# A change to a kernel

A Trainium2 kernel in raw Bass. Each change is traced through the code before it is run; then its result is given, and at the end why.

## The inputs

The reference program's inputs, by name, type and shape:

~~~text
x: float32 [2, 1024, 2048]
ctx_4096: float32 [2, 2048, 2048]
g_xattn: float32 [1]
g_ffn: float32 [1]
L0_xattn_x1_scale: float32 [1]
L0_xattn_x1_zp: float32 [1]
L0_xattn_x2_scale: float32 [1]
L0_xattn_x2_zp: float32 [1]
L0_ffn_U: float32 [2048, 512]
L0_ffn_S: float32 [512]
L0_ffn_V: float32 [2048, 512]
~~~

## The kernel

This version passes the check below. Parts that the changes do not touch are left out, as marked.

~~~python
import concourse.bass as bass
from concourse import mybir
from contextlib import ExitStack
def gated_block_program(nc, x, ctx_in, params, U_t, S, V, out):
    f32, bf16, f16 = mybir.dt.float32, mybir.dt.bfloat16, mybir.dt.float16
    i32, u8 = mybir.dt.int32, mybir.dt.uint8
    ALU, ACT, AX = mybir.AluOpType, mybir.ActivationFunctionType, mybir.AxisListType
    P = 128
    NB, SEQ, D = x.shape
    RANK = V.shape[1]
    KT = D // P
    RT = RANK // P
    W = 512
    HW = 1024
    NQ = D // W
    TB = SEQ // P
    NT = NB * TB
    CK = 2
    CQ = KT // CK
    CB = NQ * CQ
    R = 4
    G = 3
    NST = 10
    NU8 = 8
    EPS = 1e-5
    MAGIC = 1.5 * 2.0 ** 23
    XS = 2.0 ** 9
    WS = 2.0 ** 14
    HS = 2.0 ** -15
    x_rows = x.rearrange("b s d -> (b s) d")
    out_rows = out.rearrange("b s d -> (b s) d")
    ctx_k = ctx_in.rearrange("b (k p) n -> b p k n", p=P)
    V_k = V.rearrange("(k p) r -> p k r", p=P)
    U_r = U_t.rearrange("(r p) o -> p r o", p=P)
    es = ExitStack()
    with es:
        def sb(name, shape, dt):
            return es.enter_context(nc.sbuf_tensor(name, shape, dt))
        def sem(name):
            return es.enter_context(nc.semaphore(name))
        q2 = sb("q2", [P, NQ, KT, W], bf16)
        v_hl = sb("v_hl", [P, KT, 2, W], f16)
        u_hl = sb("u_hl", [P, NQ, RT, 2, W], f16)
        ring = sb("ring", [P, R, D], f32)
        corr = sb("corr", [P, D], f32)
        qn = sb("qn", [P, D], bf16)
        qT = sb("qT", [P, 2, KT, P], bf16)
        xn = sb("xn", [P, HW], f32)
        xs = sb("xs", [P, 2, 2, HW], f16)
        xT = sb("xT", [P, 2, 2, KT // 2, P], f16)
        hbuf = sb("hbuf", [P, 2, 2 * RT, P], f16)
        stage = sb("stage", [P, 2, CK, W], f32)
        u8r = sb("u8r", [P, NU8, CK * W], u8)
        ident_b = sb("ident_b", [P, P], bf16)
        ones_f = sb("ones_f", [P, P], f32)
        ones_b = sb("ones_b", [P, P], bf16)
        par = sb("par", [P, 6 + RT], f32)
        const = sb("const", [P, 24], f32)
        st1 = sb("st1", [P, NQ, 6], f32)
        st2 = sb("st2", [P, R, NQ, 6], f32)
        ln1 = sb("ln1", [P, 2, 8], f32)
        ln2 = sb("ln2", [P, 2, 8], f32)
        r1p = sb("r1p", [P, R, NQ], f32)
        bvec = sb("bvec", [P, R, 2], f32)
        ssq = sb("ssq", [P, 8 + 2 * NQ], f32)
        wsc = sb("wsc", [P, 4, 1 + NQ], f32)
        us_scale = sb("us_scale", [P, NQ, RT], f32)
        cy = sb("cy", [P, NQ], f32)
        bank = [es.enter_context(nc.psum_tensor(f"bank{i}", [P, W], f32)) for i in range(8)]
        hs, hT = hbuf[:, 0, :, :], hbuf[:, 1, :, :]
        x_u8 = qn[:, HW:D].bitcast(u8)
        s_all = corr[:, 3 * W:3 * W + RANK]
        v_raw = u_hl[:, :, :, :, :].rearrange("p n r a w -> p (n r) (a w)").bitcast(f32)
        junk_v, junk_u = xs[:, 1, 1, :].bitcast(bf16), qn[:, 0:HW]
        flat2 = lambda a: a.rearrange("p a w -> p (a w)")
        v_room = v_hl[:, :, :, :].rearrange("p k a w -> p k (a w)").bitcast(f32)
        q2_room = q2[:, :, :, :].rearrange("p n k w -> p n (k w)").bitcast(f32)\
            .rearrange("p n (s a w) -> p n s a w", s=4, a=CK)
        stages = [v_room[:, CK * i:CK * i + CK, :] for i in range(8)] + [stage[:, i, :, :] for i in range(2)]
        xT_q = lambda g: xT[:, g, :, :, :].rearrange("p a k w -> p (a k) w").bitcast(bf16)
        q_in = {0: qT[:, 1, :, :], 1: xT_q(0), 2: xT_q(1)}
        qT_of = lambda t: q_in[t] if t < G else qT[:, (t + 1) % 2, :, :]
        hT_of = lambda u: hT if u < NT - 1 else qT[:, 1, 0:2 * RT, :].bitcast(f16)
        u_raws = [v_raw[:, 3 * NQ:KT, :].rearrange("p k w -> p (k w)"),
                  v_raw[:, 2 * NQ:3 * NQ, :].rearrange("p k w -> p (k w)"),
                  flat2(stage[:, :, :, :].rearrange("p s a w -> p s (a w)")),
                  flat2(u8r[:, :, :]).bitcast(f32)]
        u_raw = lambda n: u_raws[n].rearrange("p (r w) -> p r w", r=RT)
        (C_R1, C_R2, C_C1, C_C2, C_NC1, C_NC2, _, C_F2, C_TG1, C_TG2, C_AF1, C_AF2, C_A, C_AFF,
         C_SMAX, C_SMIN, C_TV, C_EPS, C_WARM) = [const[:, i:i + 1] for i in range(19)]
        C_R, C_C, C_NC, C_F, C_TG, C_AF = [const[:, i:i + 2] for i in range(0, 12, 2)]
        P_S1, P_S2, P_Z1, P_Z2 = [par[:, i:i + 1] for i in range(4)]
        P_S, P_Z, P_G, s_col = par[:, 0:2], par[:, 2:4], par[:, 4:6], par[:, 6:6 + RT]
        par_in = sem("par_in")
        x_in = [[sem(f"x_in{i}_{n}") for n in range(NQ)] for i in range(R)]
        s_in = sem("s_in")
        stage_in = [sem(f"stage_in{i}") for i in range(NST)]
        room_in = [sem(f"room_in{i}") for i in range(4)]
        v_in = [sem(f"v_in{i}") for i in range(CQ)]
        u_in = [sem(f"u_in{n}") for n in range(NQ)]
        qT_in = sem("qT_in")
        xT_in = [sem(f"xT_in{g}") for g in range(2)]
        hT_in = sem("hT_in")
# ... lines 104 to 126 left out
        row_ready = sem("row_ready")
        t_written = sem("t_written")
        t_read = sem("t_read")
        x1_row = sem("x1_row")
        x1_pre = sem("x1_pre")
        s1_done = sem("s1_done")
        x1_ready = sem("x1_ready")
        st2_ready = sem("st2_ready")
        xn_ready = sem("xn_ready")
        xs_hi = sem("xs_hi")
        xs_lo = sem("xs_lo")
        mm3_half = sem("mm3_half")
        mm3_done = sem("mm3_done")
        h_hi = sem("h_hi")
        h_lo = sem("h_lo")
        y_done = sem("y_done")
        y_ready = sem("y_ready")
        sq_done = sem("sq_done")
        norm_sum = sem("norm_sum")
        norm_total = sem("norm_total")
        norm_root = sem("norm_root")
        norm_ready = sem("norm_ready")
        split_hi = sem("split_hi")
        split_lo = sem("split_lo")
        xt = lambda t: ring[:, t % R, :]
        xq = lambda t, n: ring[:, t % R, n * W:(n + 1) * W]
        unit = lambda t, n: G * n + t if t < G else NQ * t + n
        part_count = lambda t, h=1: 2 * t + h + 1 if t < G else 2 * G + t - G + 1
        WHOLE = (1, 5, 27, 31)
        on_dve = lambda c: c in WHOLE or c >= CQ and c % 2 == 1
        act_u8 = lambda c: c + 1 - sum(i <= c for i in WHOLE)
        dve_count = lambda c: sum(on_dve(i) for i in range(c + 1))
        pool_count = lambda c: c + 1 - dve_count(c)
        unit_bank = lambda t, n: bank[4 * (n % 2) + t] if t < G else bank[(unit(t, n) - NQ * G) % 3]
        colsum_bank = lambda b, n: bank[4 * (n % 2) + 3] if b == 0 else bank[n]
        h_bank = lambda u: bank[3 + u % 2]
        y_bank = lambda i: bank[5 + i % 3]
        chunk = lambda c: (c // CB, c % CB // CQ, c % CQ)
        q2_chunk = lambda c: flat2(q2[:, c % CB // CQ, CK * (c % CQ):CK * (c % CQ) + CK, :])
        KORD = [[12, 13, 14, 15, 8, 9, 10, 11], [0, 1, 2, 3, 4, 5, 6, 7]]
        VORD = [k // 2 for g in KORD for k in g[::2]]
        VP = KT // 2
        GROUPS = ((0, 1), (1, NQ + 1))
        xhalf = lambda t, g: ring[:, t % R, (1 - g) * HW:(2 - g) * HW]
        S1_END = lambda t: unit(t, NQ - 1) + 1
# ... lines 172 to 181 left out
        LANDED = {c: 16 * sum(SPOT[i][1] is SPOT[c][1] for i in range(c + 1)) for c in range(2 * CB)}
        NEXT = {SPOT[c][2]: c for c in range(CB, 2 * CB) if SPOT[c][2] is not None}
        block = es.enter_context(nc.Block())
        @block.gpsimd
        def _(pool):
            def op2(c):
                b, n, i = chunk(c)
                pool.wait_ge(ctx_u8, act_u8(c))
                if c == 0:
                    pool.wait_ge(centre_ready, 1)
                if b > 0:
                    pool.wait_ge(s1_done, unit(TB * b - 1, n) + 1)
                nc.gpsimd.tensor_scalar(q2_chunk(c), u8r[:, c % NU8, :], C_NC2, 1.0, ALU.add, ALU.mult)\
                    .then_inc(q2_pool, 1)
            def pre_row(t):
                pool.wait_ge(q_u8, part_count(t))
                pool.wait_ge(row_ready, t + 1)
                nc.gpsimd.tensor_scalar(xt(t), xt(t), bvec[:, t % R, 1:2], 1.0, ALU.add, ALU.mult).then_inc(x1_row, 1)
            def pre(t, n):
                pool.wait_ge(x1_row, t + 1)
                pool.wait_ge(corr_ready, NQ * (t // TB) + n + 1)
                nc.gpsimd.tensor_tensor(xq(t, n), xq(t, n), corr[:, n * W:(n + 1) * W], ALU.add).then_inc(x1_pre, 1)
# ... lines 204 to 231 left out
        def _(sp):
            def load_x(t, n):
                if t >= R:
                    sp.wait_ge(y_stored[t % R][n], 16 * (t // R))
                sp.dma_start(xq(t, n), x_rows[t * P:(t + 1) * P, n * W:(n + 1) * W]).then_inc(x_in[t % R][n], 16)
            def load_chunk(c):
                b, n, i = chunk(c)
                if c >= NST and c - NST in WHOLE:
                    sp.wait_ge(ctx_u8_dve, WHOLE.index(c - NST) + 1)
                elif c >= NST:
                    sp.wait_ge(ctx_u8, act_u8(c - NST))
                sp.dma_start(SPOT[c][0], ctx_k[b, :, CK * i:CK * i + CK, n * W:(n + 1) * W]).then_inc(SPOT[c][1], 16)
            def load_v(j):
                sp.dma_start(v_raw[:, 2 * j:2 * j + 2, :], V_k[:, 2 * j:2 * j + 2, :]).then_inc(v_in[j], 16)
            def q_transpose(t):
                sp.wait_ge(qn_ready, part_count(t))
                if t > G:
                    sp.wait_ge(s1_done, S1_END(t - 2 if t > G + 1 else 0))
                sp.dma_start_transpose(qT_of(t), qn[:, :]).then_inc(qT_in, 16)
            def x_transpose(u):
                for g in range(2):
                    sp.wait_ge(xs_hi, 2 * u + g + 1)
                    sp.wait_ge(xs_lo, 2 * u + g + 1)
                    if u >= 1:
                        sp.wait_ge(mm3_half, 2 * (u - 1) + g + 1)
                    else:
                        sp.wait_ge(s1_done, S1_END(G - 1))
                    sp.dma_start_transpose(xT[:, g, :, :, :].rearrange("p a k w -> p (a k) w"),
                                           flat2(xs[:, g, :, :])).then_inc(xT_in[g], 16)
            def h_transpose(u):
                sp.wait_ge(h_hi, u + 1)
                sp.wait_ge(h_lo, u + 1)
                if u == NT - 1:
                    sp.wait_ge(s1_done, S1_END(NT - 2))
                elif u >= 1:
                    sp.wait_ge(y_done, NQ * u)
                sp.dma_start_transpose(hT_of(u), hs.rearrange("p k w -> p (k w)")).then_inc(hT_in, 16)
            def store(u, n):
                sp.wait_ge(y_ready, NQ * u + n + 1)
                sp.dma_start(out_rows[u * P:(u + 1) * P, n * W:(n + 1) * W], xq(u, n)).then_inc(y_stored[u % R][n], 16)
            def turn(u, h=True):
                store(u, 0)
# ... lines 274 to 282 left out
                if u + R < NT:
                    load_x(u + R, 2)
                    load_x(u + R, 3)
            sp.dma_start(par[:, :], params).then_inc(par_in, 16)
            for n in (2, 3):
                load_x(0, n)
# ... lines 289 to 297 left out
            for n in range(NQ):
                load_x(3, n)
            sp.dma_start(s_all, S.rearrange("(o a) -> o a", o=1).to_broadcast([P, RANK])).then_inc(s_in, 16)
            for c in range(12, 2 * CQ + 4):
                load_chunk(c)
# ... lines 303 to 343 left out
            for i in range(R):
                for n in range(NQ):
                    sp.wait_ge(y_stored[i][n], 16 * (NT // R))
        @block.tensor
        def _(pe):
            def q_pieces(t):
                for h in range(2):
                    if t == 2:
                        pe.wait_ge(t_read, h + 1)
                    pe.wait_ge(qn_ready, part_count(t, h))
                    dst = bank[4 + 2 * (t % 2) + h][:, :].bitcast(bf16)
                    for k in range(8):
                        mm = nc.tensor.transpose(dst[:, k * P:(k + 1) * P], qn[:, (8 * h + k) * P:(8 * h + k + 1) * P],
                                                 ident_b[:, :])
                    mm.then_inc(t_written, 1)
            def need_chunk(c):
                if on_dve(c):
                    pe.wait_ge(q2_dve, dve_count(c))
                else:
                    pe.wait_ge(q2_pool, pool_count(c))
            def colsum(b, n, k0=0, k1=KT):
                if k0 == 0 and b == 0 and n >= 2:
                    pe.wait_ge(corr_ready, n - 1)
                if k0 == 0 and b > 0:
                    if n < NQ - 1:
                        pe.wait_ge(x1_ready, S1_END(TB - 1))
                    else:
                        pe.wait_ge(h_hi, TB - 1)
# ... lines 372 to 377 left out
                if k1 == KT:
                    mm.then_inc(colsum_done, 1)
            def s1_part(t, n, k0=0, k1=KT):
                i = unit(t, n)
                if k0 == 0:
# ... lines 383 to 387 left out
                    else:
                        if n == 0:
                            pe.wait_ge(qT_in, 16 * (t - G + 1))
                        if i < NQ * G + 3:
                            pe.wait_ge(x1_ready, unit(i - NQ * G, 2) + 1)
# ... lines 393 to 401 left out
                if k1 == KT:
                    mm.then_inc(s1_done, 1)
            def s1(t):
                for n in range(NQ):
                    s1_part(t, n)
            def mm3(u):
# ... lines 408 to 417 left out
                for g in range(2):
                    pe.wait_ge(xT_in[g], 16 * (u + 1))
                    for a, k in enumerate(KORD[g]):
                        if u == 0 and a % 2 == 0:
                            pe.wait_ge(split_lo, VORD.index(k // 2) + 1)
                        hi, lo = xT[:, g, 0, k % 8, :], xT[:, g, 1, k % 8, :]
                        first, last = g == 0 and a == 0, g == 1 and a == 7
# ... lines 425 to 429 left out
            def mm4(u):
                pe.wait_ge(hT_in, 16 * (u + 1))
                for n in range(NQ):
# ... lines 433 to 440 left out
                    if u == 0:
                        pe.wait_ge(split_lo, VP + RT * (n + 1))
                    t_hi, t_lo = hT_of(u)[:, 0:RT, :], hT_of(u)[:, RT:2 * RT, :]
                    for r in range(RT):
# ... lines 445 to 449 left out
            def norm_sums(g):
                c0, c1 = 8 * g, 8 * g + 8
                pe.wait_ge(sq_done, c1)
                if g == 0:
                    pe.wait_ge(corr_ready, NQ - 1)
                    dst = bank[3][:, c0:c1]
                else:
                    pe.wait_ge(corr_ready, NQ)
                    dst = bank[7][:, c0:c1]
                nc.tensor.matmul(dst, ones_f[:, :], ssq[:, c0:c1], start=True, stop=True).then_inc(norm_sum, 1)
# ... lines 460 to 523 left out
        def _(act):
            def op1(c):
                act.wait_ge(SPOT[c][1], LANDED[c])
                if c >= NU8 and c < CB or c >= CB + NU8:
                    if on_dve(c - NU8):
                        act.wait_ge(q2_dve, dve_count(c - NU8))
                    else:
                        act.wait_ge(q2_pool, pool_count(c - NU8))
                nc.scalar.activation(u8r[:, c % NU8, :], flat2(SPOT[c][0]), ACT.Identity,
                                     bias=P_Z2, scale=C_R2).then_inc(ctx_u8, 1)
            def refill(c):
                b, n, i = chunk(c)
                if SPOT[c][2] is not None:
                    act.wait_ge(ctx_u8, act_u8(SPOT[c][2]))
                act.dma_start(SPOT[c][0], ctx_k[b, :, CK * i:CK * i + CK, n * W:(n + 1) * W]).then_inc(SPOT[c][1], 16)
            def stream(a, b):
                for i in range(a, b):
                    op1(CB + i)
                    if CB + i in NEXT:
                        refill(NEXT[CB + i])
            def op2(t):
                if t < G:
                    for h in range(2):
                        act.wait_ge(q_u8, part_count(t, h))
                        if h == 1:
                            act.wait_ge(qn_ready, part_count(t, 0))
                        nc.scalar.activation(qn[:, h * HW:(h + 1) * HW], x_u8[:, h * HW:(h + 1) * HW], ACT.Identity,
                                             bias=C_NC1, accum_out=r1p[:, t % R, h:h + 1]).then_inc(qn_ready, 1)
                else:
                    act.wait_ge(q_u8, part_count(t))
                    if t >= R:
                        act.wait_ge(row_ready, t - R + 1)
                    nc.scalar.activation(qn[:, :], x_u8, ACT.Identity, bias=C_NC1,
                                         accum_out=r1p[:, t % R, 0:1]).then_inc(qn_ready, 1)
            def qT_half(t, h):
                act.wait_ge(t_written, 2 * t + h + 1)
                nc.scalar.activation(qT_of(t)[:, 8 * h:8 * h + 8, :].rearrange("p k w -> p (k w)"),
                                     bank[4 + 2 * (t % 2) + h][:, :].bitcast(bf16), ACT.Copy).then_inc(t_read, 1)
            def root1(t):
                act.wait_ge(var1_ready, t + 1)
                nc.scalar.activation(ln1[:, t % 2, 3:4], ln1[:, t % 2, 1:2], ACT.Sqrt, bias=C_EPS).then_inc(root1_ready, 1)
            def root2(u):
                act.wait_ge(var2_ready, u + 1)
                nc.scalar.activation(ln2[:, u % 2, 3:4], ln2[:, u % 2, 1:2], ACT.Sqrt, bias=C_EPS).then_inc(root2_ready, 1)
            def weight_root(g):
                w0, w1 = GROUPS[g]
                act.wait_ge(norm_total, g + 1)
                nc.scalar.activation(wsc[:, 1, w0:w1], wsc[:, 0, w0:w1], ACT.Sqrt).then_inc(norm_root, 1)
            def x_hi(u):
                act.wait_ge(ln2_ready, u + 1)
                for g in range(2):
                    if u > 0:
                        act.wait_ge(xT_in[g], 16 * u)
                    nc.scalar.activation(xs[:, g, 0, :], xhalf(u, g), ACT.Identity, bias=ln2[:, u % 2, 7:8],
                                         scale=ln2[:, u % 2, 5:6]).then_inc(xs_hi, 1)
            def hid_hi(u):
                act.wait_ge(mm3_half, 2 * u + 2)
                if u > 0:
                    act.wait_ge(hT_in, 16 * u)
                else:
                    act.wait_ge(s1_done, S1_END(G - 1))
                nc.scalar.activation(hs[:, 0:RT, :].rearrange("p k w -> p (k w)"), h_bank(u)[:, :], ACT.Copy, scale=HS)\
                    .then_inc(h_hi, 1)
            def column_correction(b, n):
                act.wait_ge(colsum_done, NQ * b + n + 1)
                if b > 0:
                    act.wait_ge(x1_pre, unit(TB * b - 1, n) + 1)
                elif n == 0:
                    act.wait_ge(const_ready, 1)
                elif n == NQ - 1:
                    act.wait_ge(smax_ready, 1)
                nc.scalar.activation(corr[:, n * W:(n + 1) * W], colsum_bank(b, n)[:, :], ACT.Identity,
                                     bias=C_AFF, scale=C_AF1).then_inc(corr_ready, 1)
            squares = [0]
            def square(i, src, junk):
                if squares[0]:
                    act.wait_ge(sq_done, squares[0])
                squares[0] += 1
                nc.scalar.activation(junk, src, ACT.Square, accum_out=ssq[:, i:i + 1]).then_inc(sq_done, 1)
            def v_square(j):
                act.wait_ge(v_in[j], 16)
                square(j, v_raw[:, 2 * j:2 * j + 2, :].rearrange("p k w -> p (k w)"), junk_v)
            def u_squares(n):
                act.wait_ge(u_in[n], 16)
                act.wait_ge(qT_in, 16)
                for i in range(2):
                    square(8 + 2 * n + i, u_raws[n][:, i * HW:(i + 1) * HW], junk_u)
            def v_high(i):
                act.wait_ge(norm_ready, 1)
                k = slice(2 * VORD[i], 2 * VORD[i] + 2)
                if i == 0:
                    act.wait_ge(ctx_u8, act_u8(CB - 1))
                    act.wait_ge(ctx_u8_dve, len(WHOLE))
                nc.scalar.activation(v_hl[:, k, 0, :], v_raw[:, k, :], ACT.Copy, scale=wsc[:, 3, 0:1])\
                    .then_inc(split_hi, 1)
            def u_load(n):
                if n == 2:
                    act.wait_ge(ctx_u8, act_u8(CB - 1))
                elif n == 3:
                    act.wait_ge(q2_pool, pool_count(CB - 1))
                    act.wait_ge(q2_dve, dve_count(CB - 1))
                else:
                    act.wait_ge(split_lo, 2 * n + 2)
                act.dma_start(u_raw(n), U_r[:, :, n * W:(n + 1) * W]).then_inc(u_in[n], 16)
            def u_high(n):
                act.wait_ge(norm_ready, 2)
                act.wait_ge(split_lo, VP + RT * (0, 0, 2, 2)[n])
                for r in range(RT):
                    nc.scalar.activation(u_hl[:, n, r, 0, :], u_raw(n)[:, r, :], ACT.Copy, scale=us_scale[:, n, r:r + 1])\
                        .then_inc(split_hi, 1)
            for n in (0, 1):
                act.dma_start(xq(0, n), x_rows[0:P, n * W:(n + 1) * W]).then_inc(x_in[0][n], 16)
            act.wait_ge(par_in, 16)
            nc.scalar.activation(C_TG, P_G, ACT.Tanh).then_inc(tanh_ready, 1)
            act.wait_ge(setup_ready, 4)
            nc.scalar.activation(C_WARM, C_EPS, ACT.Sqrt)
            root1(0)
            op1(0)
# ... lines 642 to 668 left out
            op1(24)
            op1(25)
            v_square(VORD[0])
            op1(26)
            op1(28)
            column_correction(0, 2)
            v_square(VORD[1])
            op1(29)
            op1(30)
            for j in VORD[2:5]:
                v_square(j)
            column_correction(0, 3)
            for j in VORD[5:8]:
                v_square(j)
            u_load(2)
            weight_root(0)
            u_load(3)
            root2(0)
            v_high(0)
            v_high(1)
            x_hi(0)
            for i in range(2, VP):
                v_high(i)
            u_load(0)
            u_squares(2)
            root2(1)
            u_squares(3)
            u_load(1)
            x_hi(1)
            u_squares(0)
            u_squares(1)
            root2(2)
            hid_hi(0)
            weight_root(1)
            u_high(0)
            x_hi(2)
            u_high(1)
            hid_hi(1)
            u_high(2)
            u_high(3)
            root2(3)
            x_hi(3)
            hid_hi(2)
            root1(4)
            op2(4)
            act.wait_ge(split_lo, VP + RT * NQ)
            refill(CB)
            refill(CB + 1)
# ... lines 717 to 734 left out
            hid_hi(5)
            act.wait_ge(s1_done, S1_END(TB - 1))
            for i in range(8, 12):
                refill(CB + i)
# ... lines 739 to 769 left out
        def _(dve):
            ts, stt, tt = nc.vector.tensor_scalar, nc.vector.scalar_tensor_tensor, nc.vector.tensor_tensor
            smalls = [0]
            def step(ins):
                smalls[0] += 1
                ins.then_inc(small, 1)
                dve.wait_ge(small, smalls[0])
            def early(ins):
                smalls[0] += 1
                ins.then_inc(small, 1)
            def ratios():
                dve.wait_ge(par_in, 16)
                nc.vector.reciprocal(C_R, P_S).then_inc(ratio_ready, 1)
                dve.wait_ge(ratio_ready, 1)
                step(ts(C_C, P_Z, 0.0, 255.0, ALU.max, ALU.min))
                step(ts(C_C, C_C, MAGIC, None, ALU.add))
                step(ts(C_C, C_C, MAGIC, None, ALU.subtract))
                ts(C_NC, C_C, -1.0, None, ALU.mult).then_inc(centre_ready, 1)
                dve.wait_ge(centre_ready, 1)
            def constants():
                step(tt(C_F, P_Z, C_C, ALU.subtract))
                dve.wait_ge(tanh_ready, 1)
                step(ts(C_A, C_TG1, P_S1, P_S2, ALU.mult, ALU.mult))
                step(ts(C_AF, C_F, C_A, -1.0, ALU.mult, ALU.mult))
                ts(C_AFF, C_AF1, -float(D), C_F2, ALU.mult, ALU.mult).then_inc(const_ready, 1)
                dve.wait_ge(const_ready, 1)
            def largest_s():
                dve.wait_ge(s_in, 16)
                step(nc.vector.tensor_reduce(C_SMAX, s_all, AX.X, ALU.max))
                step(nc.vector.tensor_reduce(C_SMIN, s_all, AX.X, ALU.min))
                ts(C_SMAX, C_SMIN, -1.0, C_SMAX, ALU.mult, ALU.max).then_inc(smax_ready, 1)
                dve.wait_ge(smax_ready, 1)
            def sums1(t):
                for n in range(NQ):
                    dve.wait_ge(x_in[t % R][n], 16 * (t // R + 1))
                    ins = nc.vector.bn_stats(st1[:, n, :], xq(t, n))
                ins.then_inc(st_done, 1)
            def variance1(t):
                mean, neg = ln1[:, t % 2, 0:1], ln1[:, t % 2, 2:3]
                dve.wait_ge(st_done, t + 1)
                nc.vector.bn_aggr(ln1[:, t % 2, 0:2], st1[:, :, :]).then_inc(var1_ready, 1)
                dve.wait_ge(var1_ready, t + 1)
                early(ts(neg, mean, -1.0, None, ALU.mult))
            def quantise(t):
                neg, root, y, scale, bias = [ln1[:, t % 2, i:i + 1] for i in range(2, 7)]
                dve.wait_ge(root1_ready, t + 1)
                step(nc.vector.reciprocal(y, root))
                step(ts(scale, y, C_R1, None, ALU.mult))
                step(ts(bias, neg, scale, P_Z1, ALU.mult, ALU.add))
                if 0 < t <= G:
                    dve.wait_ge(t_written, 2 * t)
                elif t > G:
                    dve.wait_ge(qT_in, 16 * (t - G))
                if t == R:
                    dve.wait_ge(sq_done, 16)
                if t < G:
                    for h in range(2):
                        ts(x_u8[:, h * HW:(h + 1) * HW], ring[:, t % R, h * HW:(h + 1) * HW], scale, bias,
                           ALU.mult, ALU.add).then_inc(q_u8, 1)
                else:
                    ts(x_u8, xt(t), scale, bias, ALU.mult, ALU.add).then_inc(q_u8, 1)
            def row_correction(t):
                dve.wait_ge(qn_ready, part_count(t))
                if t >= R:
                    dve.wait_ge(x1_row, t - R + 1)
                if t < G:
                    ins = ts(bvec[:, t % R, 1:2], r1p[:, t % R, 0:1], r1p[:, t % R, 1:2], C_AF2, ALU.add, ALU.mult)
                else:
                    ins = ts(bvec[:, t % R, 1:2], r1p[:, t % R, 0:1], C_AF2, None, ALU.mult)
                ins.then_inc(row_ready, 1)
            def op2(c):
                b, n, i = chunk(c)
                if c in WHOLE:
                    dve.wait_ge(SPOT[c][1], LANDED[c])
                    if c >= NU8:
                        dve.wait_ge(q2_dve, dve_count(c - NU8))
                    ts(u8r[:, c % NU8, :], flat2(SPOT[c][0]), C_R2, P_Z2, ALU.mult, ALU.add).then_inc(ctx_u8_dve, 1)
                    dve.wait_ge(ctx_u8_dve, WHOLE.index(c) + 1)
                else:
                    dve.wait_ge(ctx_u8, act_u8(c))
                if b > 0:
                    dve.wait_ge(s1_done, unit(TB * b - 1, n) + 1)
                ts(q2_chunk(c), u8r[:, c % NU8, :], C_NC2, None, ALU.add).then_inc(q2_dve, 1)
            def op2_b1(*odd):
                for i in odd:
                    op2(CB + i)
            def x1_unit(t, n):
                i = unit(t, n)
                dve.wait_ge(x1_pre, i + 1)
                dve.wait_ge(s1_done, i + 1)
                stt(xq(t, n), unit_bank(t, n)[:, :], C_A, xq(t, n), ALU.mult, ALU.add).then_inc(x1_ready, 1)
                dve.wait_ge(x1_ready, i + 1)
                nc.vector.bn_stats(st2[:, t % R, n, :], xq(t, n)).then_inc(st2_ready, 1)
            def x1_units(t, ns):
                for n in ns:
                    x1_unit(t, n)
            def variance2(u):
                mean, neg = ln2[:, u % 2, 0:1], ln2[:, u % 2, 2:3]
                dve.wait_ge(st2_ready, S1_END(u))
                if u >= 2:
                    dve.wait_ge(xs_hi, 2 * (u - 1))
                nc.vector.bn_aggr(ln2[:, u % 2, 0:2], st2[:, u % R, :, :]).then_inc(var2_ready, 1)
                dve.wait_ge(var2_ready, u + 1)
                early(ts(neg, mean, -1.0, None, ALU.mult))
            def scale2(u):
                neg, root, y, scale, _, bias = [ln2[:, u % 2, i:i + 1] for i in range(2, 8)]
                dve.wait_ge(root2_ready, u + 1)
                step(nc.vector.reciprocal(y, root))
                step(ts(scale, y, XS, None, ALU.mult))
                ts(bias, neg, scale, None, ALU.mult).then_inc(ln2_ready, 1)
            def stats2(u):
                variance2(u)
                scale2(u)
            def x_lo(u):
                mean, scale = ln2[:, u % 2, 0:1], ln2[:, u % 2, 5:6]
                for g in range(2):
                    if 2 * u + g > 0:
                        dve.wait_ge(xs_lo, 2 * u + g)
                    ts(xn[:, :], xhalf(u, g), mean, scale, ALU.subtract, ALU.mult).then_inc(xn_ready, 1)
                    dve.wait_ge(xn_ready, 2 * u + g + 1)
                    dve.wait_ge(xs_hi, 2 * u + g + 1)
                    tt(xs[:, g, 1, :], xn[:, :], xs[:, g, 0, :], ALU.subtract).then_inc(xs_lo, 1)
            def hid_lo(u):
                dve.wait_ge(h_hi, u + 1)
                flat = lambda a: a.rearrange("p k w -> p (k w)")
                stt(flat(hs[:, RT:2 * RT, :]), h_bank(u)[:, :], HS, flat(hs[:, 0:RT, :]), ALU.mult, ALU.subtract)\
                    .then_inc(h_lo, 1)
            def y_unit(u, n):
                i = NQ * u + n
                dve.wait_ge(y_done, i + 1)
                stt(xq(u, n), y_bank(i)[:, :], cy[:, n:n + 1], xq(u, n), ALU.mult, ALU.add).then_inc(y_ready, 1)
            def y_units(u):
                for n in range(NQ):
                    y_unit(u, n)
            def norm_sum_up(g):
                w0, w1 = GROUPS[g]
                dve.wait_ge(norm_sum, g + 1)
                if g == 0:
                    sums = bank[3][:, 0:8]
                else:
                    sums = bank[7][:, 8:16].rearrange("p (n a) -> p n a", a=2)
                nc.vector.tensor_reduce(wsc[:, 0, w0:w1], sums, AX.X, ALU.add).then_inc(norm_total, 1)
            def norm(g):
                w0, w1 = GROUPS[g]
                root, power, scale = [wsc[:, i, w0:w1] for i in range(1, 4)]
                dve.wait_ge(norm_root, g + 1)
                step(ts(root, root, C_SMAX if g else 1.0, 1e-30, ALU.mult, ALU.max))
                step(ts(power.bitcast(i32), root.bitcast(i32), 0x7F800000, None, ALU.bitwise_and))
                step(nc.vector.reciprocal(scale, power))
                step(ts(scale, scale, WS, None, ALU.mult))
                if g == 0:
                    step(ts(C_TV, power, 1.0 / (XS * HS * WS * WS), None, ALU.mult))
                    ts(C_TV, C_TV, C_TG2, None, ALU.mult).then_inc(norm_ready, 1)
                else:
                    step(ts(cy[:, :], power, C_TV, None, ALU.mult))
                    for n in range(NQ):
                        ins = ts(us_scale[:, n, :], s_col, wsc[:, 3, 1 + n:2 + n], None, ALU.mult)
                    ins.then_inc(norm_ready, 1)
                dve.wait_ge(norm_ready, g + 1)
            def v_low(i):
                k = slice(2 * VORD[i], 2 * VORD[i] + 2)
                dve.wait_ge(split_hi, i + 1)
                stt(v_hl[:, k, 1, :], v_raw[:, k, :], wsc[:, 3, 0:1], v_hl[:, k, 0, :], ALU.mult, ALU.subtract)\
                    .then_inc(split_lo, 1)
            def u_low(n):
                for r in range(RT):
                    dve.wait_ge(split_hi, VP + RT * n + r + 1)
                    stt(u_hl[:, n, r, 1, :], u_raw(n)[:, r, :], us_scale[:, n, r:r + 1], u_hl[:, n, r, 0, :],
                        ALU.mult, ALU.subtract).then_inc(split_lo, 1)
            ratios()
            sums1(0)
            variance1(0)
            quantise(0)
            op2(1)
            sums1(1)
            variance1(1)
            quantise(1)
# ... lines 947 to 954 left out
            for n in range(NQ - 1):
# ... lines 956 to 961 left out
                for t in range(G):
                    x1_unit(t, n)
                if n == 1:
                    largest_s()
                    row_correction(3)
            norm_sum_up(0)
            x1_unit(0, NQ - 1)
            norm(0)
            stats2(0)
            v_low(0)
            v_low(1)
            x1_unit(1, NQ - 1)
            x1_unit(2, NQ - 1)
            x_lo(0)
            x1_unit(3, 0)
            v_low(2)
            v_low(3)
            stats2(1)
            v_low(4)
            v_low(5)
            x1_unit(3, 1)
            v_low(6)
            v_low(7)
            x1_unit(3, 2)
            x_lo(1)
            x1_unit(3, 3)
            variance2(2)
            hid_lo(0)
            scale2(2)
            norm_sum_up(1)
            norm(1)
            u_low(0)
            x_lo(2)
            u_low(1)
            hid_lo(1)
            u_low(2)
            y_unit(0, 0)
            u_low(3)
            y_unit(0, 1)
            stats2(3)
            y_unit(0, 2)
            y_unit(0, 3)
            x_lo(3)
            sums1(4)
            hid_lo(2)
            variance1(4)
            y_unit(1, 0)
# ... lines 1009 to 1012 left out
            y_unit(1, 3)
            x1_unit(4, 0)
            sums1(5)
            variance1(5)
            x1_unit(4, 1)
            quantise(5)
            x1_units(4, (2, 3))
            stats2(4)
            row_correction(5)
            x_lo(4)
            hid_lo(3)
            y_units(2)
            x1_unit(5, 0)
            sums1(6)
            variance1(6)
            x1_unit(5, 1)
            quantise(6)
            x1_units(5, (2, 3))
# ... lines 1031 to 1112 left out
_SCALARS = ['L0_xattn_x1_scale', 'L0_xattn_x2_scale', 'L0_xattn_x1_zp', 'L0_xattn_x2_zp', 'g_xattn', 'g_ffn']
_OUTS = [((2, 1024, 2048), 'float32')]
def kernel(**inputs):
# ... lines 1116 to 1121 left out
    S = _np.asarray(inputs['L0_ffn_S'])
# ... lines 1123 to 1125 left out
    for name, a in (('x', inputs['x']), ('ctx_4096', inputs['ctx_4096']), ('params', params),
# ... lines 1127 to 1129 left out
        args.append(nc.dram_tensor(f"in_{name}_dram", a.shape, _mybir.dt.from_np(a.dtype), kind="ExternalInput").ap())
    for i, (shape, dtype) in enumerate(_OUTS):
        dt = _mybir.dt.from_np(_np.dtype(dtype))
        args.append(nc.dram_tensor(f"out_{i}_dram", shape, dt, kind="ExternalOutput").ap())
# ... lines 1134 to 1137 left out
~~~

## The check

Each version is built for the chip and then run in the instruction-level simulator with its race detector on. The run must end, and the outputs must be finite and agree with the reference within bounds. A version can fail by a data race, a semaphore race, a deadlock, NaN or inf, wrong values, a read of memory that it has not written, or a refusal by the build. The simulator fills memory that was never written with NaN and refuses most reads of bytes that still belong to an earlier tile. The race detector takes semaphore waits and drains, with what follows from them, as order. Queue order serves between TensorE's matmuls and transposes, except in the row-tile case below; on another engine it does not order a compute instruction's write after an earlier compute instruction's read, whatever the distance. It also counts as data races, when nothing orders them, two engines on one PSUM bank and 32-partition quadrant, reads included; two matmuls from different row tiles of one tiling mode into one bank and quadrant; and two Pool instructions in which different Q7 cores both read or both write the same 16 partitions, the cores being counted from each operand's start partition. A wait on an engine's compute instruction covers its earlier compute instructions. Most reads of SBUF or PSUM bytes last written under another tensor's name are refused, padding included.

## Change 1, to the kernel above

~~~diff
--- before.py
+++ after.py
@@ -22,6 +22,7 @@
     G = 3
     NST = 10
     NU8 = 8
+    XN_ACT = 3
     EPS = 1e-5
     MAGIC = 1.5 * 2.0 ** 23
     XS = 2.0 ** 9
@@ -133,6 +134,7 @@
         x1_ready = sem("x1_ready")
         st2_ready = sem("st2_ready")
         xn_ready = sem("xn_ready")
+        xn_act = sem("xn_act")
         xs_hi = sem("xs_hi")
         xs_lo = sem("xs_lo")
         mm3_half = sem("mm3_half")
@@ -570,12 +572,18 @@
                 act.wait_ge(norm_total, g + 1)
                 nc.scalar.activation(wsc[:, 1, w0:w1], wsc[:, 0, w0:w1], ACT.Sqrt).then_inc(norm_root, 1)
             def x_hi(u):
+                scale, bias = ln2[:, u % 2, 5:6], ln2[:, u % 2, 7:8]
                 act.wait_ge(ln2_ready, u + 1)
                 for g in range(2):
                     if u > 0:
                         act.wait_ge(xT_in[g], 16 * u)
-                    nc.scalar.activation(xs[:, g, 0, :], xhalf(u, g), ACT.Identity, bias=ln2[:, u % 2, 7:8],
-                                         scale=ln2[:, u % 2, 5:6]).then_inc(xs_hi, 1)
+                    nc.scalar.activation(xs[:, g, 0, :], xhalf(u, g), ACT.Identity, bias=bias, scale=scale)\
+                        .then_inc(xs_hi, 1)
+                    if u < XN_ACT:
+                        if 2 * u + g > 0:
+                            act.wait_ge(xs_lo, 2 * u + g)
+                        nc.scalar.activation(xn[:, :], xhalf(u, g), ACT.Identity, bias=bias, scale=scale)\
+                            .then_inc(xn_act, 1)
             def hid_hi(u):
                 act.wait_ge(mm3_half, 2 * u + 2)
                 if u > 0:
@@ -868,6 +876,8 @@
                 dve.wait_ge(st2_ready, S1_END(u))
                 if u >= 2:
                     dve.wait_ge(xs_hi, 2 * (u - 1))
+                if 2 <= u < XN_ACT + 2:
+                    dve.wait_ge(xn_act, 2 * (u - 1))
                 nc.vector.bn_aggr(ln2[:, u % 2, 0:2], st2[:, u % R, :, :]).then_inc(var2_ready, 1)
                 dve.wait_ge(var2_ready, u + 1)
                 early(ts(neg, mean, -1.0, None, ALU.mult))
@@ -880,15 +890,19 @@
             def stats2(u):
                 variance2(u)
                 scale2(u)
+            def x_lo_half(u, g):
+                mean, scale = ln2[:, u % 2, 0:1], ln2[:, u % 2, 5:6]
+                if u < XN_ACT:
+                    dve.wait_ge(xn_act, 2 * u + g + 1)
+                else:
+                    dve.wait_ge(xs_lo, 2 * u + g)
+                    ts(xn[:, :], xhalf(u, g), mean, scale, ALU.subtract, ALU.mult).then_inc(xn_ready, 1)
+                    dve.wait_ge(xn_ready, 2 * (u - XN_ACT) + g + 1)
+                dve.wait_ge(xs_hi, 2 * u + g + 1)
+                tt(xs[:, g, 1, :], xn[:, :], xs[:, g, 0, :], ALU.subtract).then_inc(xs_lo, 1)
             def x_lo(u):
-                mean, scale = ln2[:, u % 2, 0:1], ln2[:, u % 2, 5:6]
-                for g in range(2):
-                    if 2 * u + g > 0:
-                        dve.wait_ge(xs_lo, 2 * u + g)
-                    ts(xn[:, :], xhalf(u, g), mean, scale, ALU.subtract, ALU.mult).then_inc(xn_ready, 1)
-                    dve.wait_ge(xn_ready, 2 * u + g + 1)
-                    dve.wait_ge(xs_hi, 2 * u + g + 1)
-                    tt(xs[:, g, 1, :], xn[:, :], xs[:, g, 0, :], ALU.subtract).then_inc(xs_lo, 1)
+                x_lo_half(u, 0)
+                x_lo_half(u, 1)
             def hid_lo(u):
                 dve.wait_ge(h_hi, u + 1)
                 flat = lambda a: a.rearrange("p k w -> p (k w)")
@@ -968,34 +982,32 @@
             x1_unit(0, NQ - 1)
             norm(0)
             stats2(0)
+            x1_unit(1, NQ - 1)
             v_low(0)
-            v_low(1)
-            x1_unit(1, NQ - 1)
-            x1_unit(2, NQ - 1)
             x_lo(0)
             x1_unit(3, 0)
-            v_low(2)
-            v_low(3)
-            stats2(1)
-            v_low(4)
-            v_low(5)
-            x1_unit(3, 1)
+            variance2(1)
+            v_low(1)
+            scale2(1)
+            for i in range(2, 6):
+                v_low(i)
+            x_lo_half(1, 0)
             v_low(6)
             v_low(7)
-            x1_unit(3, 2)
-            x_lo(1)
-            x1_unit(3, 3)
+            x_lo_half(1, 1)
+            x1_unit(2, NQ - 1)
             variance2(2)
             hid_lo(0)
             scale2(2)
             norm_sum_up(1)
             norm(1)
-            u_low(0)
+            x1_unit(3, 1)
+            for n in range(3):
+                u_low(n)
             x_lo(2)
-            u_low(1)
             hid_lo(1)
-            u_low(2)
             y_unit(0, 0)
+            x1_units(3, (2, 3))
             u_low(3)
             y_unit(0, 1)
             stats2(3)
~~~

### Trace

1. The diff, hunk by hunk.
   - A constant `XN_ACT = 3` and a semaphore `xn_act` are added.
   - `x_hi(u)` on ScalarE also writes `xn` for u < 3, after waiting `xs_lo >= 2u+g`, and increments `xn_act`.
   - `variance2(u)` gains `xn_act >= 2*(u-1)` for u = 2, 3, 4.
   - `x_lo` is split into `x_lo_half(u, g)`. For u < 3 it waits on `xn_act` instead of computing `xn`. For u >= 3 the `xn_ready` wait is renumbered.
   - The VectorE main sequence is reordered: the `x1_unit`, `v_low`, `variance2`/`scale2`, `x_lo` and `u_low` calls from `stats2(0)` to `stats2(3)`.

2. Is the new ScalarE access to `xn` legal and ordered? `activation(xn[:, :], xhalf(u, g), ACT.Identity, bias=bias, scale=scale)` reads and writes fp32 SBUF with [P,1] bias and scale. The Trainium skill page on ScalarE gives `func(scale * in + bias)` with per-partition pointer operands, so it is legal.
   - u=0, g=0: there is no wait, and nothing used `xn` before.
   - g=1: `xs_lo >= 1` comes after the VectorE `tt` that read `xn` for g=0.
   - u=2, g=1: `xs_lo >= 5`. Each overwrite follows the preceding read.
   - Reader side: `xn_act >= 2u+g+1` is 1, 2, 3 up to 6, one per ScalarE write.
   - The buffer is closed by these two counts.

3. Is the hand-over to VectorE at u=3 counted right? `xn_ready` is first incremented there, and the waits are `2*(3-3)+0+1 = 1`, then 2. `xs_lo >= 6` and 7 precede the writes. The counts agree.

4. Are `ln2` slots safe with a second ScalarE reader? `variance2(2)` rewrites slot 0 after `xs_hi >= 2` and `xn_act >= 2`, so both u=0 readers are done. `variance2(4)` waits `xn_act >= 6`, which covers u=2. u=3 is read as `xn` by VectorE only. `scale2` writes columns 5 and 7 later on the same engine, after those waits. This closes.

5. Values: the old form is `(x - mean) * scale`. The new one is `x*scale + neg*scale`, the expression that already makes the high half. Both are fp32, so the difference is rounding. No fault appears here.

6. Now the VectorE order. Which `x1_unit` numbers result? NQ = 2048/512 = 4, G = 3, and `unit(t, n)` is `3n + t` for t < 3, else `4t + n`.
   - The loop `for n in range(NQ - 1)` does `for t in range(G): x1_unit(t, n)`: units 0 to 8.
   - `x1_unit(0, NQ - 1)` is unit 9.
   - After `stats2(0)`, `x1_unit(1, NQ - 1)` is unit 10.
   - The old order next ran `x1_unit(2, NQ - 1)`, unit 11, and then `x1_unit(3, 0)`, unit 12.
   - The new order runs `v_low(0)`, `x_lo(0)`, `x1_unit(3, 0)` = unit 12. Unit 11 is moved behind `x_lo_half(1, 1)`.

7. Does `x1_unit` depend on that order? Its lines are `dve.wait_ge(x1_pre, i + 1)`, `dve.wait_ge(s1_done, i + 1)`, `stt(...).then_inc(x1_ready, 1)`, `dve.wait_ge(x1_ready, i + 1)`, then `bn_stats`. For unit 12, i = 12.
   - Before it, units 0 to 10 have incremented `x1_ready` to 11.
   - Its own `stt` makes 12.
   - The wait is for 13.
   - The missing increment is unit 11's, which VectorE issues only after this wait. Among the printed lines only `x1_unit` increments `x1_ready`, and its calls are all on VectorE.
   - VectorE stops for good.

8. Could VectorE fail to reach this point, or be rescued? Up to here:
   - ScalarE runs `weight_root(0)`, `u_load(3)`, `root2(0)`, `v_high(0)`, `v_high(1)`, `x_hi(0)`.
   - `norm(0)` gives `norm_ready` 1, `stats2(0)` gives `ln2_ready` 1, and `v_low(0)` needs `split_hi` 1 from `v_high(0)`.
   - `x_hi(0)` gives `xn_act` 1 and then waits `xs_lo >= 1`. VectorE's `x_lo_half(0, 0)` supplies it, and g=1 follows.
   - `x_lo(0)` therefore completes.
   - For unit 12, the printed part of `s1_part` waits `x1_ready >= unit(0, 2) + 1 = 7`, already met. The rest of `s1_part` is left out. If `s1_done` or `x1_pre` were late, the engine would only stop sooner, at unit 12's first waits.
   - The same-engine wait is impossible whatever the others do.

9. Does any data race come earlier? `x_lo_half(0, 1)` writes `xs[:, 1, 1, :]`, which `junk_v` aliases. It waits `xs_hi >= 2`, and the `v_square` calls precede that `x_hi(0)` on ScalarE, so the wait covers them. `x_hi(0)` and the `xn` write only read `ring` after `ln2_ready`, which follows `bn_stats` of row 0. Nothing unordered is found before the stop.

10. Is `variance2(1)` also affected? It waits `st2_ready >= S1_END(1) = unit(1, 3) + 1 = 11`, and units 0 to 10 supply that. Its data are complete, so moving unit 11 behind it does not harm it by itself.

11. Next place: `u_low` moved ahead of `x_lo(2)`. ScalarE order, unchanged, is `u_high(0)`, `x_hi(2)`, `u_high(1)`.
    - In `x_hi(2)`, g=1, ScalarE now waits `xs_lo >= 5`, the first half of VectorE's `x_lo(2)`.
    - VectorE runs `u_low(0)`, `u_low(1)`, `u_low(2)` before `x_lo(2)`.
    - `u_low(1)` waits `split_hi >= VP + RT + 1 = 8 + 4 + 1 = 13` (RT is 4, since `s_all` and `v_hl` rows are 512 wide).
    - `v_high` gives 8 and `u_high(0)` gives 4, so 12. The thirteenth comes from `u_high(1)`, behind `x_hi(2)`.
    - ScalarE and VectorE would wait on each other: a second cycle, which the first hides.

12. Other waits in the reorder: `u_load(0)` needs `split_lo >= 2`, given by `v_low(1)` ahead of `scale2(1)`. `u_load(1)` needs 4, given by `v_low(3)` ahead of `x_lo_half(1, 0)`. `x_hi(1)`, g=1, needs `xs_lo >= 3` from `x_lo_half(1, 0)`. These close.

13. Weighing: the `xn` hand-over itself is sound. The first fault met is step 7, where unit 12 waits for 13 increments with only 12 possible, on every schedule. Step 11 is a second certain cycle further on. Both are hangs, and no race or wrong value comes ahead of them. The forecast is a deadlock, with VectorE stuck in `x1_unit(3, 0)` on `x1_ready`.

Verdict before the run: it deadlocks (chance of passing: 2 in 100).

### Result

The version deadlocked.

~~~text
DeadlockException: Deadlock detected!
simulate(): machine quiescent with 48 timeline(s) still parked — deadlock:
  core 0 I-1352: parked on SemWait { wait: SyncWait { sync_type: semaphore, id: 192, ant_name: Some("x1_ready"), wait_mode: sem_ge_imm, wait_value: Some(13), wait_reg: None }, receive_overhead_ns: 29 }
  core 0 I-158: parked on SemWait
~~~

## Trying a fix

Step 7 found it: the message, cut after I-158, parks I-1352 on `x1_ready` at 13, the count that unit 12's own wait asks for. Unit 11 must precede `x1_unit(3, 0)`. Step 11's slip needs mending too: `x_lo(2)` must precede `u_low(1)`. Reordering VectorE alone keeps ScalarE's order and the `xn` hand-over.

~~~diff
--- before.py
+++ after.py
@@ -986,4 +986,5 @@
             v_low(0)
             x_lo(0)
+            x1_unit(2, NQ - 1)
             x1_unit(3, 0)
             variance2(1)
@@ -996,5 +997,4 @@
             v_low(7)
             x_lo_half(1, 1)
-            x1_unit(2, NQ - 1)
             variance2(2)
             hid_lo(0)
@@ -1003,7 +1003,8 @@
             norm(1)
             x1_unit(3, 1)
-            for n in range(3):
-                u_low(n)
+            u_low(0)
             x_lo(2)
+            u_low(1)
+            u_low(2)
             hid_lo(1)
             y_unit(0, 0)
~~~

Units 9 to 15 now run in number order, so each `x1_ready` wait counts increments already issued. `x_lo(2)` gives `xs_lo` 5, which frees `x_hi(2)` and then `u_high(1)`; `u_low(1)` brings `split_lo` to 16 for `u_high(2)`. The risk is a left-out TensorE or SyncE wait on units 13 to 15, which still run later than before. No printed wait closes such a cycle, so a pass is likely. Chance of passing: 87 in 100.

The patched version passed the check.

The patched version passed, so both waits of steps 7 and 11 are now met; it was not run on a chip. The patch cures the fault. It gives up moving unit 11 behind unit 12, and `u_low(1)` and `u_low(2)` ahead of `x_lo(2)`; unit 11 still stands behind `x_lo(0)`, which it preceded before the change. "`x_lo(2)` must precede `u_low(1)`" is too strong: `act.wait_ge(xs_lo, 2 * u + g)` needs only its first half, and only in the kept ScalarE order. The `u_low` hunk was not run alone.

## Why change 1 failed

The rule comes from the code: `x1_unit` uses its index as the count, so VectorE has to issue units in index order. Before the change, `x1_unit(2, NQ - 1)` stood ahead of `x1_unit(3, 0)`. The second rule: a wait added to one engine may not stand ahead of what the other engine needs in order to meet it. Before the change, `x_hi` had no wait on `xs_lo`, and `x_lo(2)` preceded `u_low(1)`.

A chip would hang too (not run): the awaited increment stands behind the wait in the same engine's stream. The Trainium skill's page on debugging hangs names an unsatisfiable set of semaphore waits as a usual cause.

The trace in hindsight. Step 7 decided it, and the run agrees. Step 6 rests partly on the unit loop, some of whose lines are left out, and step 7's remark on who increments `x1_ready` covers the printed lines only; the message shows that the awaited count was never reached, but does not print the count of 12. Step 8 touched left-out `s1_part` lines without needing them.

Step 11's second cycle was never met in a run, since the patch removed it together with the first, but it recounts from the printed lines. The failing run does not settle the findings on races and values in steps 2 to 5. The patched version's pass agrees with them, for it keeps the `xn` hand-over as the change wrote it.

To carry over. When calls that wait on a shared counter by their own index are reordered on one engine, recount the increments issued before each wait. When the other engine of a hand-over gains a new wait, walk both queues together.
